# A change to a kernel

A Trainium2 kernel in Tile for eight cores. Each change is traced through the code before it is run; then its result is given, and at the end why.

## The inputs

From the reference program:

~~~python
kernel_name = 'mk_xattn_ffn_d1_seqx_r8_9f8753'
~~~

The reference program's inputs, by name, type and shape, before any split over the cores:

~~~text
x: bfloat16 [8, 256, 128]
ctx_512: bfloat16 [8, 1601, 64]
L0_xattn_Wq: bfloat16 [128, 128]
L0_xattn_bq: bfloat16 [128]
L0_xattn_Wk: bfloat16 [64, 128]
L0_xattn_bk: bfloat16 [128]
L0_xattn_Wv: bfloat16 [64, 128]
L0_xattn_bv: bfloat16 [128]
L0_ffn_norm_weight: bfloat16 [128]
L0_ffn_router_w: bfloat16 [8, 128]
L0_ffn_sw1: bfloat16 [128, 512]
L0_ffn_sb1: bfloat16 [512]
L0_ffn_sw2: bfloat16 [512, 128]
L0_ffn_sb2: bfloat16 [128]
L0_ffn_ew1: bfloat16 [8, 128, 512]
L0_ffn_eb1: bfloat16 [8, 512]
L0_ffn_ew2: bfloat16 [8, 512, 128]
L0_ffn_eb2: bfloat16 [8, 128]
~~~

## The kernel

This version passes the check below.

~~~python
import concourse.bass as bass
from concourse import mybir
from concourse.libnrt import (
    PhysicalAddress,
    get_dma_mask_from_physical,
    logical_to_physical_core_id,
)
BF = mybir.dt.bfloat16
F32 = mybir.dt.float32
ALU = mybir.AluOpType
ACT = mybir.ActivationFunctionType
X = mybir.AxisListType.X
LK = 1601
NT = 13
LAST = LK - 12 * 128
def input_shard_spec():
    ax = ("core_a", "core_b", "hbm")
    return {"x": (ax, None, None), "ctx_512": (ax, None, None)}
def kernel(tc, ins, outs):
    nc = tc.nc
    pe, act, dve, pool_e, sp = nc.tensor, nc.scalar, nc.vector, nc.gpsimd, nc.sync
    ins = {k: v[tuple(slice(None) for _ in v.shape)] for k, v in ins.items()}
    out = outs[0][:, :, :]
    x, ctx = ins["x"], ins["ctx_512"]
    ET = mybir.EngineType
    def row(name):
        return ins[name].rearrange("(o f) -> o f", o=1)
    with (
        nc.allow_non_contiguous_dma(reason="small vectors"),
        tc.sbuf_pool(name="sb", bufs=1) as sb,
        tc.sbuf_pool(name="rot", bufs=4) as rot,
        tc.psum_pool(name="psA", bufs=4) as psA,
        tc.psum_pool(name="psB", bufs=3) as psB,
        tc.psum_pool(name="psC", bufs=1) as psC,
        tc.manual_schedule(engines={ET.PE, ET.Activation, ET.DVE, ET.Pool}),
    ):
        x_sb = sb.tile([128, 2, 128], BF, name="x_sb")
        ctx_sb = sb.tile([128, NT + 1, 64], BF, name="ctx_sb")
        wq = sb.tile([128, 128], BF, name="wq")
        wk = sb.tile([128, 128], BF, name="wk")
        bq = sb.tile([128, 1], BF, name="bq")
        wvb = sb.tile([65, 128], BF, name="wvb")
        vec = sb.tile([128, 128], BF, name="vec")
        cb2 = sb.tile([128, 128], BF, name="cb2")
        b1r = sb.tile([128, 512], BF, name="b1r")
        w1s = [sb.tile([128, n, 512], BF, name=f"w1_{k}") for k, n in enumerate((1, 2, 2, 2, 2))]
        w2s = [sb.tile([128, n, 4, 128], BF, name=f"w2_{k}") for k, n in enumerate((1, 2, 2, 2, 2))]
        def load_experts(g):
            if g == 0:
                sp.dma_start(out=w1s[0][:, 0, :], in_=ins["L0_ffn_sw1"])
                sp.dma_start(
                    out=w2s[0][:, 0, :, :], in_=ins["L0_ffn_sw2"].rearrange("(p b) o -> p b o", b=4)
                )
            else:
                es = slice(2 * g - 2, 2 * g)
                sp.dma_start(out=w1s[g][:], in_=ins["L0_ffn_ew1"][es].rearrange("e d h -> d e h"))
                sp.dma_start(
                    out=w2s[g][:], in_=ins["L0_ffn_ew2"][es].rearrange("e (p b) o -> p e b o", b=4)
                )
        dve.memset(wk[64:128, :], 0.0)
        dve.memset(vec[:], 0.0)
        dve.memset(cb2[:], 0.0)
        act.dma_start(out=wk[0:64, :], in_=ins["L0_xattn_Wk"])
        act.preload_act_table_set("natural_log_exp_and_others")
        sp.dma_start(out=x_sb[:], in_=x[0].rearrange("(p i) d -> p i d", i=2))
        pool_e.dma_start(out=wq[:], in_=ins["L0_xattn_Wq"])
        pool_e.memset(ctx_sb[0:LAST, 13, :], 0.0)
        pool_e.dma_start(
            out=ctx_sb[:, 0:12, :], in_=ctx[0, 0:1536, :].rearrange("(p j) d -> p j d", j=12)
        )
        pool_e.memset(b1r[:], 0.0)
        sp.dma_start(out=bq[:], in_=ins["L0_xattn_bq"].rearrange("(p f) -> p f", f=1))
        sp.dma_start(out=ctx_sb[0:LAST, 12, :], in_=ctx[0, 1536:LK, :])
        sp.dma_start(out=wvb[0:64, :], in_=ins["L0_xattn_Wv"])
        sp.dma_start(out=wvb[64:65, :], in_=row("L0_xattn_bv"))
        sp.dma_start(out=vec[0:8, :], in_=ins["L0_ffn_router_w"])
        sp.dma_start(out=vec[8:9, :], in_=row("L0_ffn_norm_weight"))
        sp.dma_start(out=b1r[0:8, :], in_=ins["L0_ffn_eb1"])
        sp.dma_start(out=b1r[8:9, :], in_=row("L0_ffn_sb1"))
        load_experts(1)
        load_experts(2)
        sp.dma_start(out=cb2[0:8, :], in_=ins["L0_ffn_eb2"])
        sp.dma_start(out=cb2[8:9, :], in_=row("L0_ffn_sb2"))
        load_experts(3)
        load_experts(4)
        load_experts(0)
        ident = sb.tile([128, 128], BF, name="ident")
        identf = sb.tile([128, 128], F32, name="identf")
        ctxT = sb.tile([65, NT * 128], BF, name="ctxT")
        va = sb.tile([128, NT, 129], BF, name="va")
        warm = sb.tile([128, 512], BF, name="warm")
        eps = sb.tile([128, 1], F32, name="eps")
        eps2 = sb.tile([128, 1], F32, name="eps2")
        every = sb.tile([128, 8, 256], BF, name="every")
        comb = sb.tile([128, 2, 128], F32, name="comb")
        corr = sb.tile([128, 128], F32, name="corr")
        r8 = sb.tile([128, 2, 8], F32, name="r8")
        dve.memset(warm[:], 0.0)
        pool_e.memset(ident[:], 0.0)
        pool_e.affine_select(
            out=ident[:], in_=ident[:], compare_op=ALU.not_equal, fill=1.0, base=0,
            pattern=[[-1, 128]], channel_multiplier=1,
        )
        pool_e.memset(ctxT[64:65, :], 1.0)
        dve.memset(eps[:], 1e-5)
        dve.memset(eps2[:], 1e-13)
        dve.memset(va[:, :, 128:129], 1.0)
        pool_e.tensor_copy(identf[:], ident[:])
        pool_e.memset(comb[:], 0.0)
        pool_e.memset(comb[:, :, 8:9], 1.0)
        pool_e.memset(corr[:], 0.0)
        pool_e.memset(every[:], 0.0)
        pool_e.memset(r8[:], -1.0)
        wp = psC.tile([128, 512], F32, name="wp", tag="c")
        def warm_up(n, w=512):
            for _ in range(n):
                pe.matmul(wp[:, 0:w], lhsT=warm[:, 0:128], rhs=warm[:, 0:w], start=True, stop=True)
        warm_up(5)
        st = sb.tile([128, 2, 6], F32, name="st")
        mv = sb.tile([128, 2, 2], F32, name="mv")
        rstd = sb.tile([128, 2], F32, name="rstd")
        xn = sb.tile([128, 2, 128], BF, name="xn")
        xnT = sb.tile([128, 256], BF, name="xnT")
        qs = sb.tile([128, 256], BF, name="qs")
        m_sb = sb.tile([128, 128], BF, name="m_sb")
        bqk = sb.tile([128, 1], F32, name="bqk")
        wqkT = sb.tile([128, 256], BF, name="wqkT")
        def ctx_t(a, b, copy):
            tp = psA.tile([128, 1024], BF, name="tp", tag="a")
            for j in range(a, b):
                n = LAST if j == 12 else 128
                pe.transpose(
                    tp[:, (j - a) * 128 : (j - a) * 128 + n],
                    ctx_sb[0:n, j : j + 2, :].rearrange("p j d -> p (j d)"), ident[0:n, 0:n],
                )
            w = min(LK, b * 128) - a * 128
            copy(ctxT[0:64, a * 128 : a * 128 + w], tp[0:64, 0:w])
        qps = {}
        def ln1(i):
            dve.bn_stats(out=st[:, i, :], in_=x_sb[:, i, :])
            dve.bn_aggr(out=mv[:, i, :], in_=st[:, i, :])
            act.activation(rstd[:, i : i + 1], mv[:, i, 1:2], ACT.Ln, bias=eps[:])
            act.activation(rstd[:, i : i + 1], rstd[:, i : i + 1], ACT.Exp, scale=-0.5)
        def ln1_apply(i):
            dve.tensor_scalar(
                xn[:, i, :], x_sb[:, i, :], mv[:, i, 0:1], rstd[:, i : i + 1],
                op0=ALU.subtract, op1=ALU.mult,
            )
        def query_t(i):
            xp = psB.tile([128, 128], BF, name="xp", tag="b")
            pe.transpose(xp[:], xn[:, i, :], ident[:])
            dve.tensor_copy(xnT[:, i * 128 : (i + 1) * 128], xp[:])
        def query(i):
            qp = psB.tile([128, 128], F32, name="qp", tag="b")
            pe.matmul(
                qp[:], lhsT=m_sb[:], rhs=xnT[:, i * 128 : (i + 1) * 128], start=True, stop=True
            )
            return qp
        ln1(0)
        ln1(1)
        wp1 = psB.tile([128, 256], BF, name="wp1", tag="b")
        pe.transpose(wp1[:, 128:256], wk[:], ident[:])
        pe.transpose(wp1[:, 0:128], wq[:], ident[:])
        act.copy(wqkT[:], wp1[:])
        warm_up(1, 256)
        ctx_t(0, 2, dve.tensor_copy)
        ln1_apply(0)
        mp = psB.tile([128, 129], F32, name="mp", tag="b")
        pe.matmul(mp[:, 0:128], lhsT=wqkT[:, 0:128], rhs=wqkT[:, 128:256], start=True, stop=True)
        pe.matmul(mp[:, 128:129], lhsT=wqkT[:, 128:256], rhs=bq[:], start=True, stop=True)
        query_t(0)
        act.copy(m_sb[:], mp[:, 0:128])
        dve.tensor_copy(bqk[:], mp[:, 128:129])
        ln1_apply(1)
        ctx_t(2, 4, dve.tensor_copy)
        qp = query(0)
        act.activation(qs[:, 0:128], qp[:], ACT.Identity, bias=bqk[:])
        query_t(1)
        ctx_t(4, 8, dve.tensor_copy)
        pT = sb.tile([128, 2, NT, 128], BF, name="pT")
        groups = ((0, 4), (4, 8), (8, 12), (12, 13))
        def exps(i, g):
            a, b = groups[g]
            n0 = LAST if a == 12 else 128
            sp_ = psB.tile([128, 512], F32, name="sp_", tag="b")
            for j in range(a, b):
                n = LAST if j == 12 else 128
                pe.matmul(
                    sp_[0:n, (j - a) * 128 : (j - a + 1) * 128],
                    lhsT=ctxT[:, j * 128 : j * 128 + n], rhs=qs[0:65, i * 128 : (i + 1) * 128],
                    start=True, stop=True,
                )
            act.activation(
                pT[0:n0, i, a:b, :],
                sp_[0:n0, 0 : 128 * (b - a)].rearrange("p (j q) -> p j q", q=128), ACT.Exp,
            )
        def values(g):
            a, b = groups[g]
            n0 = LAST if a == 12 else 128
            vv = psA.tile([128, 512], F32, name="vv", tag="a")
            for j in range(a, b):
                n = LAST if j == 12 else 128
                pe.matmul(
                    vv[0:n, (j - a) * 128 : (j - a + 1) * 128],
                    lhsT=ctxT[:, j * 128 : j * 128 + n], rhs=wvb[:], start=True, stop=True,
                )
            dve.tensor_copy(
                va[0:n0, a:b, 0:128],
                vv[0:n0, 0 : 128 * (b - a)].rearrange("p (j o) -> p j o", o=128),
            )
        ovs = {}
        def pv(i, g):
            a, b = groups[g]
            if g == 0:
                ovs[i] = psA.tile([128, 129], F32, name="ov", tag="a")
            for j in range(a, b):
                n = LAST if j == 12 else 128
                pe.matmul(
                    ovs[i][:], lhsT=pT[0:n, i, j, :], rhs=va[0:n, j, :],
                    start=(j == 0), stop=(j == 12),
                )
        x2 = sb.tile([128, 2, 128], F32, name="x2")
        rs = sb.tile([128, 2], F32, name="rs")
        xn2 = sb.tile([128, 2, 128], F32, name="xn2")
        st2 = sb.tile([128, 2, 6], F32, name="st2")
        mv2 = sb.tile([128, 2, 2], F32, name="mv2")
        rstd2 = sb.tile([128, 2], F32, name="rstd2")
        vT = sb.tile([128, 9], F32, name="vT")
        hT = sb.tile([128, 256], BF, name="hT")
        hTf = sb.tile([128, 256], F32, name="hTf")
        def residual(i):
            dve.reciprocal(rs[:, i : i + 1], ovs[i][:, 128:129])
            residual2(i)
        def residual2(i):
            dve.scalar_tensor_tensor(
                x2[:, i, :], ovs[i][:, 0:128], rs[:, i : i + 1], x_sb[:, i, :],
                op0=ALU.mult, op1=ALU.add,
            )
        def stats2(i):
            dve.bn_stats(out=st2[:, i, :], in_=x2[:, i, :])
            dve.bn_aggr(out=mv2[:, i, :], in_=st2[:, i, :])
        def norm_act(i):
            act.activation(
                rstd2[:, i : i + 1], mv2[:, i, 1:2], ACT.Ln, bias=eps2[:], scale=1.0 + 1e-8
            )
            act.activation(rstd2[:, i : i + 1], rstd2[:, i : i + 1], ACT.Exp, scale=-0.5)
        def norm_dve(i):
            dve.tensor_scalar(
                xn2[:, i, :], x2[:, i, :], mv2[:, i, 0:1], rstd2[:, i : i + 1],
                op0=ALU.subtract, op1=ALU.mult,
            )
        def normed(i):
            qsl = slice(i * 128, (i + 1) * 128)
            hp = psB.tile([128, 128], F32, name="hp", tag="b")
            pe.transpose(hp[:], xn2[:, i, :], identf[:])
            act.activation(hT[:, qsl], hp[:], ACT.Copy, scale=vT[:, 8:9])
            act.activation(hTf[:, qsl], hp[:], ACT.Copy, scale=vT[:, 8:9])
        pr = sb.tile([128, 2, 8], F32, name="pr")
        t8 = sb.tile([128, 2, 8], F32, name="t8")
        pm = sb.tile([128, 2, 8], F32, name="pm")
        den = sb.tile([128, 2], F32, name="den")
        cT = sb.tile([128, 256], BF, name="cT")
        def router(i):
            lg = psC.tile([128, 8], F32, name="lg", tag="c")
            pe.matmul(
                lg[:], lhsT=hTf[:, i * 128 : (i + 1) * 128], rhs=vT[:, 0:8], start=True, stop=True
            )
            act.activation(pr[:, i, :], lg[:], ACT.Exp, scale=-1.0)
            yield
            dve.tensor_scalar(pr[:, i, :], pr[:, i, :], 1.0, None, op0=ALU.add)
            yield
            dve.reciprocal(pr[:, i, :], pr[:, i, :])
            yield
            dve.max(out=t8[:, i, :], in_=pr[:, i, :])
            yield
            dve.tensor_copy(r8[:, i, 0:2], t8[:, i, 0:2])
            dve.scalar_tensor_tensor(
                den[:, i : i + 1], t8[:, i, 0:1], 1e-6, t8[:, i, 1:2], op0=ALU.add, op1=ALU.add
            )
            yield
            dve.match_replace(
                out=pm[:, i, :], in_to_replace=r8[:, i, :], in_values=pr[:, i, :], imm_value=-2.0
            )
            dve.reciprocal(den[:, i : i + 1], den[:, i : i + 1])
            yield
            dve.scalar_tensor_tensor(
                comb[:, i, 0:8], pm[:, i, :], 0.0, pr[:, i, :], op0=ALU.is_lt, op1=ALU.mult
            )
            yield
            dve.tensor_scalar(
                comb[:, i, 0:8], comb[:, i, 0:8], den[:, i : i + 1], None, op0=ALU.mult
            )
            yield
        def comb_t(i):
            cp = psC.tile([128, 128], F32, name="cp", tag="c")
            pe.transpose(cp[:], comb[:, i, :], identf[:])
            act.copy(cT[:, i * 128 : (i + 1) * 128], cp[:])
        b1f = sb.tile([128, 4, 9], F32, name="b1f")
        b1h = sb.tile([128, 4, 9], BF, name="b1h")
        nb1 = sb.tile([128, 4, 9], F32, name="nb1")
        acc = sb.tile([128, 2, 128], F32, name="acc")
        mine = sb.tile([128, 2, 128], BF, name="mine")
        def weights(e):
            k, s = (0, 0) if e == 8 else (e // 2 + 1, e % 2)
            return w1s[k][:, s, :].rearrange("d (p b) -> d b p", b=4), w2s[k][:, s, :, :]
        def act_blocks(e):
            return 3 if e in (3, 5, 7) else 2
        class Job:
            def __init__(self, e, tiles):
                self.e, self.tiles = e, tiles
                self.na = act_blocks(e)
                self.n = 128 * len(tiles)
                self.per = 512 // self.n
            def up(self):
                w1e, _ = weights(self.e)
                c0 = self.tiles[0] * 128
                self.hs = rot.tile([128, 4, self.n], BF, name="hs", tag=f"hs{self.n}")
                self.hps = []
                for b in range(4):
                    if b % self.per == 0:
                        self.hps.append(psA.tile([128, self.per, self.n], F32, name="hps", tag="a"))
                    pe.matmul(
                        self.hps[-1][:, b % self.per, :], lhsT=w1e[:, b, :],
                        rhs=hT[:, c0 : c0 + self.n], start=True, stop=True,
                    )
            def relu(self):
                for b in range(4):
                    if b < self.na:
                        act.activation(
                            self.hs[:, b, :], self.hps[b // self.per][:, b % self.per, :],
                            ACT.Relu, bias=b1f[:, b, self.e : self.e + 1],
                        )
                m = 4 - self.na
                if m == 0:
                    return
                dve.tensor_tensor(
                    self.hs[:, self.na :, :], self.hps[-1][:, self.per - m : self.per, :],
                    nb1[:, self.na :, self.e : self.e + 1].to_broadcast([128, m, self.n]),
                    op=ALU.max,
                )
            def down(self, other=None):
                _, w2e = weights(self.e)
                if other is None:
                    self.eo = psB.tile([128, 2, 128], F32, name="eo", tag="b")
                else:
                    self.eo = other.eo
                for s, i in enumerate(self.tiles):
                    for b in range(4):
                        pe.matmul(
                            self.eo[:, i, :], lhsT=self.hs[:, b, s * 128 : (s + 1) * 128],
                            rhs=w2e[:, b, :], start=(b == 0), stop=(b == 3 and self.e != 8),
                        )
                    if self.e == 8:
                        pe.matmul(
                            self.eo[:, i, :], lhsT=cT[:, i * 128 : (i + 1) * 128], rhs=cb2c[:],
                            start=False, stop=True,
                        )
            def combine(self, how="pool"):
                e, m = self.e, len(self.tiles)
                if how == "add":
                    dve.tensor_tensor(acc[:], self.eo[:], acc[:], op=ALU.add)
                elif how == "pool":
                    part = rot.tile([128, 2, 128], F32, name="part", tag="part")
                    dve.tensor_tensor(
                        part[:], self.eo[:], comb[:, :, e : e + 1].to_broadcast([128, 2, 128]),
                        op=ALU.mult,
                    )
                    pool_e.tensor_tensor(
                        acc[:], (x2 if e == 0 else acc)[:], part[:], op=ALU.add
                    )
                else:
                    for i in range(2):
                        dve.scalar_tensor_tensor(
                            (mine if how == "out" else acc)[:, i, :], self.eo[:, i, :],
                            comb[:, i, e : e + 1], acc[:, i, :], op0=ALU.mult, op1=ALU.add,
                        )
        cb2c = sb.tile([128, 128], BF, name="cb2c")
        def fix_biases():
            cp = psC.tile([128, 9], F32, name="cp", tag="c")
            for e in range(9):
                _, w2e = weights(e)
                for b in range(act_blocks(e), 4):
                    pe.matmul(
                        cp[:, e : e + 1], lhsT=w2e[:, b, :], rhs=b1h[:, b, e : e + 1],
                        start=(b == act_blocks(e)), stop=(b == 3),
                    )
            act.copy(corr[:, 0:9], cp[:])
            yield
            cq = psC.tile([128, 128], F32, name="cq", tag="c")
            pe.transpose(cq[:], corr[:], identf[:])
            dve.tensor_tensor(cb2c[:], cq[:], cb2[:], op=ALU.add)
        def load_vectors():
            vtp = psB.tile([128, 128], BF, name="vtp", tag="b")
            pe.transpose(vtp[:], vec[:], ident[:])
            dve.tensor_copy(vT[:], vtp[:, 0:9])
        def load_biases():
            btp = psB.tile([128, 4, 128], BF, name="btp", tag="b")
            b1v = b1r[:].rearrange("e (p b) -> e b p", b=4)
            for b in range(4):
                pe.transpose(btp[:, b, :], b1v[:, b, :], ident[:])
            dve.tensor_copy(b1f[:], btp[:, :, 0:9])
            pool_e.tensor_copy(b1h[:], b1f[:])
            pool_e.tensor_scalar(nb1[:], b1f[:], -1.0, None, op0=ALU.mult)
        gate = tc.collective(replica_groups=[list(range(8))], shared_outs=[every[:]], sems=1)
        cc = gate.__enter__()
        good = sb.tile([128, 2], F32, name="good")
        total = sb.tile([1, 2], F32, name="total")
        bad = sb.tile([1, 1], mybir.dt.int32, name="bad")
        onesf = sb.tile([128, 128], F32, name="onesf")
        pool_e.memset(onesf[:], 1.0)
        def count_bad():
            dve.tensor_scalar(good[:], rs[:], 1e-30, 1e30, op0=ALU.max, op1=ALU.min)
            dve.tensor_tensor(good[:], good[:], rs[:], op=ALU.is_equal)
            yield
            gp = psC.tile([128, 2], F32, name="gp", tag="c")
            pe.matmul(gp[:], lhsT=onesf[:], rhs=good[:], start=True, stop=True)
            yield
            act.copy(total[:], gp[0:1, :])
            pool_e.tensor_tensor(total[:, 0:1], total[:, 0:1], total[:, 1:2], op=ALU.add)
            pool_e.tensor_scalar(bad[:], total[:, 0:1], -1.0, 256.0, op0=ALU.mult, op1=ALU.add)
        def drain(gen, n=99):
            for _ in range(n):
                if next(gen, 0) == 0:
                    return
        exps(0, 0)
        qp = query(1)
        dve.tensor_scalar(qs[:, 128:256], qp[:], bqk[:], None, op0=ALU.add)
        exps(0, 1)
        ctx_t(8, 13, dve.tensor_copy)
        values(0)
        exps(0, 2)
        values(1)
        exps(0, 3)
        exps(1, 0)
        values(2)
        pv(0, 0)
        exps(1, 1)
        values(3)
        pv(0, 1)
        pv(0, 2)
        exps(1, 2)
        pv(0, 3)
        residual(0)
        stats2(0)
        load_vectors()
        pv(1, 0)
        exps(1, 3)
        norm_act(0)
        pv(1, 1)
        pv(1, 2)
        pv(1, 3)
        dve.reciprocal(rs[:, 1:2], ovs[1][:, 128:129])
        norm_dve(0)
        residual2(1)
        stats2(1)
        load_biases()
        warm_up(1)
        normed(0)
        norm_act(1)
        norm_dve(1)
        t0 = [Job(e, [0]) for e in (0, 1)]
        t1 = [Job(e, [1]) for e in (0, 1)]
        both = [Job(e, [0, 1]) for e in (2, 3, 4, 5, 6, 8, 7)]
        r0, r1, cb, fix = router(0), router(1), count_bad(), fix_biases()
        t0[0].up()
        next(r0)
        t0[0].relu()
        t0[1].up()
        drain(r0, 3)
        next(fix)
        normed(1)
        t0[1].relu()
        t0[0].down()
        t1[0].up()
        drain(r0, 2)
        next(r1)
        drain(r0, 2)
        t1[0].relu()
        drain(r0)
        t1[1].up()
        t0[1].down()
        drain(r1, 3)
        t1[1].relu()
        drain(r1, 3)
        both[0].up()
        t1[0].down(t0[0])
        both[0].relu()
        drain(r1)
        t1[0].combine()
        both[1].up()
        t1[1].down(t0[1])
        both[1].relu()
        t1[1].combine()
        next(cb)
        for k in range(2, 7):
            both[k].up()
            both[k - 2].down()
            both[k].relu()
            both[k - 2].combine("stt" if k == 6 else "pool")
            if k == 2:
                comb_t(0)
                comb_t(1)
            if k in (3, 4):
                drain(cb, 1)
            if k == 5:
                drain(fix, 1)
        n_bad = nc.values_load(
            bad[:], engines=[ET.PE, ET.Activation, ET.DVE, ET.Pool], min_val=0, max_val=256,
            skip_runtime_bounds_check_because="a count of 256 rows",
        )
        both[5].down()
        both[6].down()
        both[5].combine("add")
        both[6].combine("out")
        with tc.If(n_bad > 0, preferred_fallthrough_block=False):
            cm = sb.tile([128, 4], F32, name="cm")
            nm = sb.tile([128, 1], BF, name="nm")
            for i in range(2):
                qsl = slice(i * 128, (i + 1) * 128)
                for c in range(4):
                    w = min(512, LK - c * 512)
                    sc = psA.tile([128, 512], F32, name="sc", tag="a")
                    pe.matmul(
                        sc[:, 0:w], lhsT=qs[0:64, qsl], rhs=ctxT[0:64, c * 512 : c * 512 + w],
                        start=True, stop=True,
                    )
                    dve.tensor_reduce(cm[:, c : c + 1], sc[:, 0:w], axis=X, op=ALU.max)
                dve.tensor_reduce(nm[:], cm[:], axis=X, op=ALU.max, negate=True)
                np_ = psB.tile([65, 128], F32, name="np_", tag="b")
                pe.matmul(np_[64:65, :], lhsT=nm[:], rhs=ident[:], start=True, stop=True)
                act.copy(qs[64:65, qsl], np_[64:65, :])
            for i in range(2):
                for g in range(4):
                    exps(i, g)
                    pv(i, g)
                residual(i)
                stats2(i)
                norm_act(i)
                norm_dve(i)
                normed(i)
                for _ in router(i):
                    pass
                comb_t(i)
            for e in (0, 1, 2, 3, 4, 5, 6, 8, 7):
                job = Job(e, [0, 1])
                job.up()
                job.relu()
                job.down()
                job.combine("pool" if e == 0 else "add" if e == 8 else "out" if e == 7 else "stt")
        ov_out = out.flatten().rearrange("(r p f) -> p r f", r=8, p=128)
        mine_f = mine[:].rearrange("p i f -> p (i f)")
        if True:
            for arm in tc.SwitchCoreId([mybir.EngineType.Pool]):
                rank = arm.logical % 8
                if rank == 0:
                    cc.wait_entry_barrier(synchronizes=[every[:]])
                    inc = 0
                    for r in range(1, 8):
                        src = logical_to_physical_core_id(arm.logical + r, arm.node_id_4)
                        inc += bin(get_dma_mask_from_physical(src, arm.pa.phys)).count("1")
                    cc.wait_inc(cc.sems[0], inc, acquire=[every[:]])
                else:
                    root = logical_to_physical_core_id(arm.logical - rank, arm.node_id_4)
                    pa = PhysicalAddress.from_phys(root, node_id=arm.node_id_4)
                    cc.remote_dma(
                        every[:, rank, :], mine_f, remote_sem=cc.sems[0], pid=pa.pnc,
                        routing_id=pa.rid,
                        dma_engine_mask=get_dma_mask_from_physical(arm.pa.phys, root),
                    )
        gate.__exit__(None, None, None)
        sp.dma_start(out=ov_out[:, 0, :], in_=mine_f)
        sp.dma_start(out=ov_out[:, 1:8, :], in_=every[:, 1:8, :])
~~~

## The check

Each version is built for the chip and then run in the instruction-level simulator with its race detector on. The run must end, and the outputs must be finite and agree with the reference within bounds. A version can fail by a data race, a semaphore race, a deadlock, NaN or inf, wrong values, a read of memory that it has not written, or a refusal by the build. The simulator fills memory that was never written with NaN and refuses most reads of bytes that still belong to an earlier tile. Tile gives a tile its slot at its first write; tiles of one tag take their slots in the order in which the code first writes them, while other ready work may be reordered; a deadlock over slots is found when the kernel is built.

## Change 1, to the kernel above

~~~diff
--- before.py
+++ after.py
@@ -57,17 +57,19 @@
                 sp.dma_start(
                     out=w2s[g][:], in_=ins["L0_ffn_ew2"][es].rearrange("e (p b) o -> p e b o", b=4)
                 )
+        warm = sb.tile([128, 512], BF, name="warm")
+        dve.memset(warm[:], 0.0)
         dve.memset(wk[64:128, :], 0.0)
         dve.memset(vec[:], 0.0)
         dve.memset(cb2[:], 0.0)
-        act.dma_start(out=wk[0:64, :], in_=ins["L0_xattn_Wk"])
         act.preload_act_table_set("natural_log_exp_and_others")
         sp.dma_start(out=x_sb[:], in_=x[0].rearrange("(p i) d -> p i d", i=2))
         pool_e.dma_start(out=wq[:], in_=ins["L0_xattn_Wq"])
         pool_e.memset(ctx_sb[0:LAST, 13, :], 0.0)
-        pool_e.dma_start(
+        sp.dma_start(
             out=ctx_sb[:, 0:12, :], in_=ctx[0, 0:1536, :].rearrange("(p j) d -> p j d", j=12)
         )
+        sp.dma_start(out=wk[0:64, :], in_=ins["L0_xattn_Wk"])
         pool_e.memset(b1r[:], 0.0)
         sp.dma_start(out=bq[:], in_=ins["L0_xattn_bq"].rearrange("(p f) -> p f", f=1))
         sp.dma_start(out=ctx_sb[0:LAST, 12, :], in_=ctx[0, 1536:LK, :])
@@ -88,14 +90,12 @@
         identf = sb.tile([128, 128], F32, name="identf")
         ctxT = sb.tile([65, NT * 128], BF, name="ctxT")
         va = sb.tile([128, NT, 129], BF, name="va")
-        warm = sb.tile([128, 512], BF, name="warm")
         eps = sb.tile([128, 1], F32, name="eps")
         eps2 = sb.tile([128, 1], F32, name="eps2")
         every = sb.tile([128, 8, 256], BF, name="every")
         comb = sb.tile([128, 2, 128], F32, name="comb")
         corr = sb.tile([128, 128], F32, name="corr")
         r8 = sb.tile([128, 2, 8], F32, name="r8")
-        dve.memset(warm[:], 0.0)
         pool_e.memset(ident[:], 0.0)
         pool_e.affine_select(
             out=ident[:], in_=ident[:], compare_op=ALU.not_equal, fill=1.0, base=0,
@@ -111,11 +111,11 @@
         pool_e.memset(corr[:], 0.0)
         pool_e.memset(every[:], 0.0)
         pool_e.memset(r8[:], -1.0)
-        wp = psC.tile([128, 512], F32, name="wp", tag="c")
         def warm_up(n, w=512):
+            wp = psC.tile([128, 512], F32, name="wp", tag="c")
             for _ in range(n):
                 pe.matmul(wp[:, 0:w], lhsT=warm[:, 0:128], rhs=warm[:, 0:w], start=True, stop=True)
-        warm_up(5)
+        warm_up(6)
         st = sb.tile([128, 2, 6], F32, name="st")
         mv = sb.tile([128, 2, 2], F32, name="mv")
         rstd = sb.tile([128, 2], F32, name="rstd")
@@ -157,14 +157,13 @@
             )
             return qp
         ln1(0)
+        wp1 = psB.tile([128, 256], BF, name="wp1", tag="b")
+        pe.transpose(wp1[:, 0:128], wq[:], ident[:])
+        pe.transpose(wp1[:, 128:256], wk[:], ident[:])
+        act.copy(wqkT[:], wp1[:])
         ln1(1)
-        wp1 = psB.tile([128, 256], BF, name="wp1", tag="b")
-        pe.transpose(wp1[:, 128:256], wk[:], ident[:])
-        pe.transpose(wp1[:, 0:128], wq[:], ident[:])
-        act.copy(wqkT[:], wp1[:])
-        warm_up(1, 256)
-        ctx_t(0, 2, dve.tensor_copy)
         ln1_apply(0)
+        ctx_t(0, 4, dve.tensor_copy)
         mp = psB.tile([128, 129], F32, name="mp", tag="b")
         pe.matmul(mp[:, 0:128], lhsT=wqkT[:, 0:128], rhs=wqkT[:, 128:256], start=True, stop=True)
         pe.matmul(mp[:, 128:129], lhsT=wqkT[:, 128:256], rhs=bq[:], start=True, stop=True)
@@ -172,11 +171,10 @@
         act.copy(m_sb[:], mp[:, 0:128])
         dve.tensor_copy(bqk[:], mp[:, 128:129])
         ln1_apply(1)
-        ctx_t(2, 4, dve.tensor_copy)
         qp = query(0)
         act.activation(qs[:, 0:128], qp[:], ACT.Identity, bias=bqk[:])
+        ctx_t(4, 8, dve.tensor_copy)
         query_t(1)
-        ctx_t(4, 8, dve.tensor_copy)
         pT = sb.tile([128, 2, NT, 128], BF, name="pT")
         groups = ((0, 4), (4, 8), (8, 12), (12, 13))
         def exps(i, g):
@@ -423,10 +421,10 @@
                 if next(gen, 0) == 0:
                     return
         exps(0, 0)
+        ctx_t(8, 13, dve.tensor_copy)
         qp = query(1)
         dve.tensor_scalar(qs[:, 128:256], qp[:], bqk[:], None, op0=ALU.add)
         exps(0, 1)
-        ctx_t(8, 13, dve.tensor_copy)
         values(0)
         exps(0, 2)
         values(1)
@@ -454,7 +452,7 @@
         residual2(1)
         stats2(1)
         load_biases()
-        warm_up(1)
+        warm_up(3)
         normed(0)
         norm_act(1)
         norm_dve(1)
@@ -467,7 +465,7 @@
         t0[0].relu()
         t0[1].up()
         drain(r0, 3)
-        next(fix)
+        warm_up(2)
         normed(1)
         t0[1].relu()
         t0[0].down()
@@ -502,7 +500,7 @@
                 comb_t(1)
             if k in (3, 4):
                 drain(cb, 1)
-            if k == 5:
+            if k in (4, 5):
                 drain(fix, 1)
         n_bad = nc.values_load(
             bad[:], engines=[ET.PE, ET.Activation, ET.DVE, ET.Pool], min_val=0, max_val=256,
~~~

### Trace

1. Hunks in order.
 - Setup: `warm` and its memset move ahead of `dve.memset(wk[64:128, :], 0.0)`. The `wk` load moves from `act` to `sp`, and the `ctx_sb[:, 0:12, :]` load from `pool_e` to `sp`.
 - The old `warm` lines go.
 - `wp` (psC, tag "c", one slot) is now made inside `warm_up`; the first call issues 6 matmuls.
 - `wp1`, its two transposes (order swapped) and `act.copy(wqkT...)` go before `ln1(1)`; `warm_up(1, 256)` goes. `ctx_t(0, 2)` and `ctx_t(2, 4)` become `ctx_t(0, 4)` (psA).
 - `ctx_t(4, 8)` goes before `query_t(1)`.
 - `ctx_t(8, 13)` goes before `query(1)`.
 - `warm_up(1)` becomes `warm_up(3)`.
 - `next(fix)` becomes `warm_up(2)`.
 - `fix` advances at k = 4 and k = 5.

2. Are the moved DMAs legal on `sp`? The Trainium skill's DMA page says that a cast during DMA needs the GpSimd queue, and the old `ctx` load was there. So is `ctx` a float32 source? The passing kernel already issues `sp.dma_start(out=ctx_sb[0:LAST, 12, :], in_=ctx[0, 1536:LK, :])`, the same source tensor into the same bf16 tile, so no cast is involved. `wk` came from `act`, which is HWDGE like `sp`. The ctx pattern gives 128 partitions with one run of 12 × 64 × 2 = 1536 bytes each, far below the descriptor limit. The partition is dim 0. Both loads are legal.

3. Do the moved loads overlap other writes? The `wk` DMA writes partitions 0–63 and the DVE memset 64–127. The ctx DMA writes blocks 0–11, the other `sp` DMA block 12 on rows 0–64, and Pool's memset block 13 on rows 0–64. All are disjoint. Readers are tile accesses, so Tile supplies the waits whichever queue issues the DMA.

4. Names: `warm` is made and zeroed before the definition of `warm_up`, and nothing later rebinds it. All 512 columns are written before the first matmul reads them.

5. `ctx_t(0, 4)`: j = 0, 1, 3 write `tp` columns 0–127, 128–255, 384–511; the tile has 1024 bf16 columns, 2 KiB, one bank. j = 3 reads blocks 3 and 4, both loaded. `w = min(1601, 512) - 0 = 512`, so `ctxT[0:64, 0:512]` is filled, the same range as the two former calls.
 `ctx_t(8, 13)`: j = 12 writes columns 512–576, and `w = 1601 - 1024 = 577`. That agrees: 4 × 128 + 65 = 577. At j = 11 the read spans block 12 on 128 rows, of which rows 65–127 were never written. Could that NaN spread? Those elements land in output rows 64–127, and the copy takes `tp[0:64, 0:w]` only. Contraction is over rows for a fixed output row, so rows 0–63 stay clean.

6. The swapped transposes put `wq` in columns 0–127 and `wk` in 128–255, as `mp` expects. Does the second destroy the first? The PSUM page has a transpose clear the bank's written bits but not its data. Nothing accumulates there. Closed.

7. Manual order and psB (three slots): `wp1`, `mp`, `xp0`, `qp0`, `xp1`, `sp_`(0,0), `qp1`, `sp_`(0,1).
 - `qp0` needs `wp1` freed by `act.copy(wqkT)`, which on ACT follows the table preload and ln1(0)'s two activations.
 - `xp1` can take `xp0`'s slot, freed by the `xnT` copy, or `mp`'s, freed by `act.copy(m_sb...)` and the `bqk` copy. On DVE the `bqk` copy follows ln1_apply(0), the `ctxT(0,4)` copy and the `xnT` copy for tile 0; PE issues their sources before `query(0)`.
 - `sp_`(0,0) can take the other of these two slots.
 - `qp1` needs `qp0` freed by ACT's Identity, which waits for `bqk`, already issued.
 No engine waits on something queued behind its own blocked instruction. Closed.

8. New DVE order: `ln1_apply(1)`, copy of ctx 4–8, `xnT` copy for tile 1, copy of ctx 8–13, `qs` tile 1. `ln1_apply(1)` waits for the Ln and Exp of `ln1(1)`, which now stand behind `act.copy(wqkT)`; that waits only for PE transposes of loaded weights. The PE transposes of ctx 4–8 wait on no later DVE work, psA having four slots. `exps(0, 0)` reads `ctxT` columns 0–511 and `exps(0, 1)` columns 512–1023, each copied earlier in the code.

9. psC, one slot, in write order: wp (6), wp (3), lg0, wp (2), lg1, comb_t cp, comb_t cp, gp, fix's cp, cq. Can the third wp stall? It needs lg0's reader, `act.activation(pr[:, i, :], lg[:], ACT.Exp...)`, which `next(r0)` issued earlier. On ACT that Exp follows `normed(0)` and needs only lg0's matmul, which is ahead on PE. The wp tiles have PE as their only accessor, so their release follows PE's own matmuls, which the TensorE page says complete in program order. Then lg1 comes after `normed(1)`, with nothing unfinished holding the bank.

10. Does the single bank meet a PE write against an ACT read? The pair lg0 then wp(2) is a slot reuse: the new write waits for the old tile's release, which depends on all its accessors. There is no collision.

11. `fix` moved: does anything read `corr` or `cb2c` too early? `both` holds e = 2, 3, 4, 5, 6, 8, 7, so e = 8 is index 5.
 - k = 2: `both[0].down()`, comb_t both.
 - k = 3: `drain(cb, 1)` writes gp.
 - k = 4: `drain(cb, 1)` issues `act.copy(total[:], gp[0:1, :])` and ends; then `drain(fix, 1)` writes cp and issues `act.copy(corr[:, 0:9], cp[:])`. The yield gives None, and `None == 0` is false; `n` is 1, so one step is taken.
 - k = 5: cq's transpose and `dve.tensor_tensor(cb2c...)`.
 - k = 6: `both[4].down()`, e = 6, no `cb2c`.
 `both[5].down()` with `rhs=cb2c[:]` follows the loop, after the write.

12. Could k = 4 lock? On ACT the order is relu of both[4], total copy, corr copy, then relu of both[5]. On PE gp precedes fix's cp, which waits for the total copy; both[5].up() follows. The corr copy waits for fix's matmuls, ahead of that up. At k = 5 cq waits for the corr copy. There is no cycle. `b1h` was written long before by `load_biases`, and the weights are waited for through their tiles.

13. The accumulation groups in fix's cp share a bank but run one after another, each complete before the next `start`; clearing bits leaves finished columns intact. `comb_t` and lg no longer lie between its two halves, and `corr` has no other writer after Pool's memset.

14. Weighing: no fault was found. The riskiest new access is the single psC slot taken by `warm_up(2)` between lg0 and lg1; it closes because lg0's Exp is issued in `next(r0)`. Second is the late `cb2c`, closed by `both[5].down()` standing after the loop. The forecast is a pass.

Verdict before the run: it passes the check (chance of passing: 93 in 100).

### Result

The version passed the check.

## Why change 1 passed

A near version deadlocked:

~~~text
concourse.bass_interp.DeadlockException: Deadlock detected!
Tile lg_410 (needed by I-411, InstMatmult from kernel.py::263) is waiting for a slot of tag 'c' of pool 'psC' (bufs=1); all of that tag's slots are held by wp_186.
If the tiles on a line above must be live at the same time, raise bufs= for their tag or give some of them another tag.
Core 0, ins I-412, InstActivation from kernel.py::266 deadlocked waiting for instruction I-411, InstMatmult from kernel.py::263 to complete in instruction I-412
Core 0, ins I-413, InstActivation from kernel.py::327 deadlocked waiting for instruction I-412, InstActivation from kernel.py::266 to start in instruction I-413
[cut]
~~~

From that version to this one:

~~~diff
--- before.py
+++ after.py
@@ -112,6 +112,6 @@
         pool_e.memset(every[:], 0.0)
         pool_e.memset(r8[:], -1.0)
-        wp = psC.tile([128, 512], F32, name="wp", tag="c")
         def warm_up(n, w=512):
+            wp = psC.tile([128, 512], F32, name="wp", tag="c")
             for _ in range(n):
                 pe.matmul(wp[:, 0:w], lhsT=warm[:, 0:128], rhs=warm[:, 0:w], start=True, stop=True)
~~~

The riskiest place is the one slot of `psC`, tag "c", where `warm_up(2)` now stands after `next(r0)`. Tile frees a slot only after all accessors of its tile. With `wp = psC.tile([128, 512], F32, name="wp", tag="c")` inside `warm_up`, each call makes its own tile. The order of first writes is wp, wp, lg, wp, lg. The second wp is finished with at `warm_up(3)`, ahead of lg's matmul on PE. The third needs only the first lg's reader, `act.activation(pr[:, i, :], lg[:], ACT.Exp, scale=-1.0)`, which was already issued.

The near version made one wp outside the function. Its last matmuls, in `warm_up(2)`, stand behind lg's matmul in PE's fixed order, so its slot cannot be freed before lg runs, and lg cannot run before it is freed. The message names exactly this: `lg_410` (needed by I-411) waits while the slot is "held by wp_186". I-412, the Exp, then waits for I-411.

The passing kernel also made wp once, but its last use, `warm_up(1)`, came before `normed(0)` and before any lg. The rule comes from the code's slot count and order, and from the message.

The trace in hindsight. The forecast was right. Step 9 decided it: it lists wp as separate tiles on either side of the first lg, and closes the third by the Exp issued in `next(r0)`. It does not spell out that making wp inside `warm_up` is what splits the lifetime; step 1 records that edit. The recounts hold: width 577 for `ctx_t(8, 13)`, index 5 for e = 8, and fix's two advances at k = 4 and k = 5 before `both[5].down()`. The pass settles for the simulator the doubts over the unwritten rows in step 5, the slot order in step 7 and the late `cb2c` in step 11; nothing was run on a chip.

To carry over. When a helper's calls are added after other tiles of a one-slot tag under a manual schedule, check whether its tile is made per call or once: a tile made once holds the slot until its last call, and any tile of that tag first written in between cannot get it.
